# A change to a kernel

A Trainium2 kernel in raw Bass. Each change is traced through the code before it is run; then its result is given, and at the end why.

## The inputs

The reference program's inputs, by name, type and shape:

~~~text
x: float32 [3125, 128]
src: int32 [100000]
dst: int32 [100000]
L0_gnn_Wl0: float32 [128, 256]
L0_gnn_bl0: float32 [256]
L0_gnn_Wr0: float32 [128, 256]
L0_gnn_Wl1: float32 [256, 128]
L0_gnn_bl1: float32 [128]
L0_gnn_Wr1: float32 [256, 128]
L0_gnn_scale0: float32 []
L0_gnn_scale1: float32 []
L1_gnn_in_W: float32 [128, 128]
L1_gnn_in_b: float32 [128]
L1_gnn_dn_W: float32 [3, 128, 128]
L1_gnn_dn_b: float32 [3, 128]
L1_gnn_dn_g: float32 [3, 128]
L1_gnn_dn_beta: float32 [3, 128]
L1_gnn_pool_w: float32 [3, 128]
L1_gnn_bot_W: float32 [128, 128]
L1_gnn_bot_b: float32 [128]
L1_gnn_up_W: float32 [3, 256, 128]
L1_gnn_up_b: float32 [3, 128]
L1_gnn_up_g: float32 [3, 128]
L1_gnn_up_beta: float32 [3, 128]
L1_gnn_out_W: float32 [128, 128]
L1_gnn_out_b: float32 [128]
~~~

## The kernel

This version passes the check below. Parts that the changes do not touch are left out, as marked.

~~~python
from contextlib import ExitStack
import concourse.bass as bass
from concourse import mybir
ALU = mybir.AluOpType
ACT = mybir.ActivationFunctionType
AX = mybir.AxisListType
F32 = mybir.dt.float32
F16 = mybir.dt.float16
BF16 = mybir.dt.bfloat16
FP8 = mybir.dt.float8e4
I32 = mybir.dt.int32
U32 = mybir.dt.uint32
P = 128
NODES, FEAT, EDGES = 3125, 128, 100000
TILES = -(-NODES // P)
TAIL = NODES - (TILES - 1) * P
PAD = TILES * P
BLOCKS = 7
BLOCK = 448
COLS = BLOCKS * BLOCK
assert NODES <= COLS <= PAD
WIN = 8
WINDOWS = COLS // WIN
SLOTS = 384
CHUNKS = SLOTS // P
GRAIN = 32
ROWS = (EDGES - SLOTS) // GRAIN + 1
GROUPS = 4
KEYS = TILES * WIN
CHUNK_DESTS = ((0, 6), (0, WIN), (5, WIN))
LATE_WINDOWS = (NODES - 1) // WIN
BATCH = 8
BATCHES = WINDOWS // BATCH
PAIRS = WINDOWS // 2
BATCH_PAIRS = BATCH // 2
HOT_STEPS = 1 + CHUNKS
BUILD_BANKS = 6
COUNT = 0.125
MOST = 15 * COUNT
BLOCK_BATCHES = BLOCK // (BATCH * WIN)
FIRST_SUMS = 6
SUMS_PER_PAIR = 2
CHECKS = -(-BATCHES // 2)
CHECK_LAG = BATCH_PAIRS * BLOCK_BATCHES + 4
EP, EC = 125, 800
DMA = 16
GEN_STEPS = EC + TILES
SUMS = [("agg", 0), ("agg", 1), ("agg", 2), ("deg", 0), ("agg", 3), ("agg", 4), ("deg", 1), ("agg", 5), ("deg", 2),
        ("agg", 6), ("deg", 3)] + [("agg", u) for u in range(7, 12)]
LEVEL_NODES = (NODES, NODES // 2, NODES // 4, NODES // 8)
CONVS = (("in", 0, 0, 1, None), ("dn", 0, 1, 1, 0), ("dn", 1, 2, 1, 1), ("dn", 2, 3, 1, 2), ("bot", 3, 4, 1, None),
         ("up", 2, 5, 2, 0), ("up", 1, 7, 2, 1), ("up", 0, 9, 2, 2), ("out", 0, 11, 1, None))
W_SLOTS = 12
POOLED = (2, 3, 4)
UNSCALED = (1, 5)
FIRST_UNIT = 3
V_IN_B, V_DN_B, V_DN_G, V_DN_BETA, V_POOL, V_BOT_B, V_UP_B, V_UP_G, V_UP_BETA, V_OUT_B = 0, 1, 4, 7, 10, 13, 14, 17, 20, 23
V_ROWS = 24
HALF = 12 * P
UNIT_SCALE = 8192.0
RSQRT_MAGIC = 1597463007.0
GROUPS4 = [(t, min(4, TILES - t)) for t in range(0, TILES, 4)]
GROUPS2 = [(t, min(2, TILES - t)) for t in range(0, TILES, 2)]
TANH_CLAMP = 7.99881172180175781
BELOW_1 = 1.0 - 2.0 ** -24
TANH_P = (-2.76076847742355e-16, 2.00018790482477e-13, -8.60467152213735e-11, 5.12229709037114e-08,
          1.48572235717979e-05, 6.37261928875436e-04, 4.89352455891786e-03)
TANH_Q = (1.19825839466702e-06, 1.18534705686654e-04, 2.26843463243900e-03, 4.89352518554385e-03)
FAN = 16
WHOLE_STEPS = (4096, 256, 16, 1)
INDEX_STEPS = WHOLE_STEPS[1:]
def score_keys(level):
    return [(2 * level + half, WHOLE_STEPS) for half in range(2)]
def tie_keys(level):
    return [k for lv in range(level - 1, -1, -1) for k in score_keys(lv)] + [(6, INDEX_STEPS)]
def gnn_kernel(nc, a, out):
    with ExitStack() as ctx:
        def sb(name, shape, dt):
            return ctx.enter_context(nc.sbuf_tensor(name, shape, dt))
        def sem(name):
            return ctx.enter_context(nc.semaphore(name))
        def dram(name, shape, dt):
            return nc.dram_tensor(name, shape, dt, kind="Internal").ap()
        last_row = dram("last_row", (EDGES // GRAIN,), F32)
        src_table = dram("src_table", (ROWS, SLOTS), I32)
        dst_table = dram("dst_table", (ROWS, SLOTS), I32)
        dk_dram = dram("dk_dram", (4, 2 * TILES, P), F32)
        xs_dram = dram("xs_dram", (3, P, PAD), F32)
        gen_table = {n: dram(f"gen_table{n}", (PAD, n), F16) for n in (256, 512)}
        adj = sb("adj", [P, TILES * PAD], FP8)
        region1 = sb("region1", [P, 6400], F32)
        region2 = sb("region2", [P, 6400], F32)
        region3 = sb("region3", [P, 6400], F32)
        ident = sb("ident", [P, P], F32)
        iota_lo = sb("iota_lo", [P, P, 2], BF16)
        iota_key = sb("iota_key", [P, KEYS, 2], BF16)
        win_base = sb("win_base", [P, GROUPS], F32)
        row_f = sb("row_f", [P, GROUPS], F32)
        row_i = sb("row_i", [P, GROUPS], U32)
        uncovered = sb("uncovered", [P, 2 * GROUPS], F32)
        chunk2_dest = sb("chunk2_dest", [P, GROUPS], F32)
        parts = sb("parts", [P, 6400], F32)
        nodebuf = sb("nodebuf", [P, PAD], F32)
        weights = sb("weights", [P, W_SLOTS, P], F32)
        scales = sb("scales", [P, 2], F32)
        vec_rows = sb("vec_rows", [V_ROWS, P], F32)
        vecs = sb("vecs", [P, V_ROWS], F32)
# ... lines 108 to 111 left out
        bn = sb("bn", [P, 10], F32)
        block_sums = sb("block_sums", [P, BLOCKS], F32)
        tiny = sb("tiny", [P, 12, TILES], F32)
        dcol = sb("dcol", [P, 4, 2, TILES], F32)
# ... lines 116 to 139 left out
        def halves(level):
            return (0, HALF), (HALF, NODES if level == 0 else COLS)
        def tiles(ap):
            return ap.rearrange("p (t f) -> p t f", t=TILES)
        def per_node(col, n=FEAT):
            return col.rearrange("p (t o) -> p t o", o=1).broadcast_to((P, TILES, n))
# ... lines 146 to 164 left out
        d_all = region1[:, PAD:PAD + COLS]
        k_all = region3[:, 0:COLS]
        abs_w = parts[:, 3200:3200 + W_SLOTS * P].rearrange("p (s f) -> p s f", s=W_SLOTS)
        diag_fits = region1[:, 4800:4800 + 7 * P].rearrange("p (n f) -> p n f", n=7)
# ... lines 169 to 171 left out
        last_all = region1[:, 1024:1024 + EDGES // GRAIN]
        compared = region2[:, 0:EDGES // GRAIN]
        edge_src = region2[:, 3200:3200 + GROUPS * SLOTS].bitcast(I32).rearrange("p (g s) -> p g s", g=GROUPS)
        edge_dst = region2[:, 4800:4800 + GROUPS * SLOTS].bitcast(I32).rearrange("p (g s) -> p g s", g=GROUPS)
        work = [region1[:, 4352 + SLOTS * k:4352 + SLOTS * (k + 1)] for k in range(4)]
        lo_rows = region2[:, 0:GROUPS * SLOTS].rearrange("p (g s) -> p g s", g=GROUPS)
        key_rows = region2[:, 1600:1600 + GROUPS * SLOTS].rearrange("p (g s) -> p g s", g=GROUPS)
        by_edge = region1[:, 0:CHUNKS * 512].bitcast(BF16).rearrange("p (k b c w) -> p k b c w", k=2, c=CHUNKS, w=BATCH)
        hot_lo = region3[:, 0:2 * CHUNKS * BATCH * 64].bitcast(BF16).rearrange(
            "p (r c j n i) -> p r c j n i", r=2, c=CHUNKS, j=BATCH_PAIRS, i=2)
        hot_key = region1[:, 1600:1600 + 2 * CHUNKS * BATCH * KEYS // 2].bitcast(BF16).rearrange(
            "p (r c j n i) -> p r c j n i", r=2, c=CHUNKS, j=BATCH_PAIRS, i=2)
        loops = region3[:, 3100:3100 + P]
        excess_junk = parts[:, 3200:3200 + TILES * BATCH * WIN].bitcast(BF16).rearrange("p (t n) -> p t n", t=TILES)
        adj_words = adj[:, :].bitcast(U32).rearrange("p (t n) -> p t n", t=TILES)
        psum = ctx.enter_context(nc.psum_tensor("psum", [P, 8, 512], F32))
        edges_in = sem("edges_in")
        table_in = sem("table_in")
        last_picked = sem("last_picked")
        last_out = sem("last_out")
        last_back = sem("last_back")
        pool_step = sem("pool_step")
        consts_ready = sem("consts_ready")
        rows_known = sem("rows_known")
        gathered = [sem(f"gathered{g}") for g in range(GROUPS)]
        keyed = sem("keyed")
        turned = sem("turned")
        by_edge_ready = sem("by_edge_ready")
        dve_step = sem("dve_step")
        hot_ready = sem("hot_ready")
        pair_done = sem("pair_done")
        bank_free = sem("bank_free")
        loops_ready = sem("loops_ready")
        excess_ready = sem("excess_ready")
        sums0_done = sem("sums0_done")
        sums0_out = sem("sums0_out")
        adj_placed = sem("adj_placed")
        adj_ready = sem("adj_ready")
        pads_zeroed = sem("pads_zeroed")
        x_in = sem("x_in")
        weights_in = sem("weights_in")
        vec_turned = sem("vec_turned")
        abs_ready = sem("abs_ready")
        bound_ready = sem("bound_ready")
        diag_ready = sem("diag_ready")
        row_ready = sem("row_ready")
        centered = sem("centered")
        squared = sem("squared")
        h0_ready = sem("h0_ready")
        h0_squared = sem("h0_squared")
# ... lines 222 to 280 left out
        gen_table_out = sem("gen_table_out")
        gen_ids_in = sem("gen_ids_in")
        gen_rows_in = [sem(f"gen_rows_in{n}") for n in range(len(SUMS))]
        gen_ids_ready = sem("gen_ids_ready")
        gen_hot_ready = sem("gen_hot_ready")
        gen_used = sem("gen_used")
        gen_summed = sem("gen_summed")
        gen_degrees_back = sem("gen_degrees_back")
        block = ctx.enter_context(nc.Block())
        N_WEIGHTS = 15
        def chunk_keys(pair):
            return [(0 if pair >= LATE_WINDOWS // 2 else j0 * TILES, j1 * TILES) for j0, j1 in CHUNK_DESTS]
        loop_parts = [sum(-(-(c + 1) * BLOCK // P) - c * BLOCK // P for c in range(b + 1)) for b in range(BLOCKS)]
        def row_of(vector):
            return vector.rearrange("(o n) -> o n", o=1)
        def load_x(eng, signal):
            whole = (TILES - 1) * P
            eng.dma_start(nodebuf[:, 0:whole].rearrange("p (t f) -> p t f", f=FEAT),
                          a["x"][0:whole, :].rearrange("(t p) f -> p t f", p=P)).then_inc(signal, DMA)
            eng.dma_start(nodebuf[0:TAIL, whole:PAD], a["x"][whole:NODES, :]).then_inc(signal, DMA)
        @block.sync
        def _(sp):
            sp.dma_start(dst_in, a["dst"].rearrange("(p c) -> p c", p=EP)).then_inc(edges_in, DMA)
            sp.wait_ge(last_picked, 1)
            sp.dma_start(last_row.rearrange("(p c) -> p c", p=EP), last_in).then_inc(last_out, DMA)
# ... lines 306 to 315 left out
            for i, (kind, level, slot, slots, norm) in enumerate(CONVS):
# ... lines 317 to 325 left out
                if i == 0 or CONVS[i - 1][1] != level:
                    if i == 0:
                        sp.wait_ge(proj_done, 2 * TILES)
                    sp.wait_ge(blocks_out, BLOCKS * (FIRST_UNIT + i))
                    sp.dma_start(d_all, row[0:1, 0:COLS].broadcast_to((P, COLS))).then_inc(db_in, DMA)
                    if level > 0:
# ... lines 332 to 343 left out
        def _(pool):
            pool.memset(ident[:], 0.0).then_inc(pool_step, 1)
            pool.wait_ge(pool_step, 1)
            pool.affine_select(out=ident[:], in_=ident[:], compare_op=ALU.not_equal, fill=1.0, base=0,
                               pattern=[[-1, P]], channel_multiplier=1).then_inc(consts_ready, 1)
            pool.iota(win_base[:], pattern=[[P * WIN, GROUPS]], base=0, channel_multiplier=WIN,
                      allow_small_or_imprecise_dtypes=True).then_inc(consts_ready, 1)
            pool.iota(iota_lo[:], pattern=[[1, P], [0, 2]], base=0, channel_multiplier=0,
                      allow_small_or_imprecise_dtypes=True).then_inc(consts_ready, 1)
            pool.iota(iota_key[:], pattern=[[1, KEYS], [0, 2]], base=0, channel_multiplier=0,
                      allow_small_or_imprecise_dtypes=True).then_inc(consts_ready, 1)
            pool.memset(ones[:], 1.0).then_inc(consts_ready, 1)
            pool.memset(below_full[:], -MOST).then_inc(consts_ready, 1)
            for n, step in enumerate(WHOLE_STEPS):
                pool.iota(steps_iota[:, n, :], pattern=[[step, FAN]], base=-sum(WHOLE_STEPS[:n]), channel_multiplier=0,
                          allow_small_or_imprecise_dtypes=True).then_inc(consts_ready, 1)
            pool.iota(keys[:, 6, :], pattern=[[-P, TILES]], base=4095, channel_multiplier=-1,
                      allow_small_or_imprecise_dtypes=True).then_inc(consts_ready, 1)
            pool.memset(adj_words[:, :, COLS // 4:PAD // 4], 0).then_inc(adj_placed, 1)
            pool.wait_ge(rows_known, 1)
            pool.wait_ge(table_in, 4 * DMA)
            for g in range(GROUPS):
                for rows, table in ((edge_src, src_table), (edge_dst, dst_table)):
                    pool.indirect_dma_start(out=rows[:, g, :], out_offset=None, in_=table,
                                            in_offset=bass.IndirectOffsetOnAxis(ap=row_i[:, g:g + 1], axis=0)
                                            ).then_inc(gathered[g], DMA)
            pool.wait_ge(loops_ready, 1)
            for b in range(BLOCKS):
                pool.wait_ge(bank_free, BUILD_BANKS + BATCH_PAIRS * BLOCK_BATCHES * (b + 1))
                for t in range(b * BLOCK // P, -(-(b + 1) * BLOCK // P)):
                    c0, c1 = max(t * P, b * BLOCK), min((t + 1) * P, (b + 1) * BLOCK)
                    diag = adj[:, t * PAD + c0:t * PAD + c1]
                    pool.tensor_tensor(diag, diag, loops[:, c0 - t * P:c1 - t * P], ALU.add, saturate=False).then_inc(adj_ready, 1)
            pool.wait_ge(flag_ready, 1)
            general = pool.value_load(flag[0:1, 0:1], min_val=0, max_val=1)
            with pool.If(general > 0):
                pool.wait_ge(sums0_out, BLOCKS)
                pool.iota(gen_cols, pattern=[[1, COLS]], base=0, channel_multiplier=0,
                          allow_small_or_imprecise_dtypes=True).then_inc(gen_const, 1)
                pool.iota(gen_nodes, pattern=[[P, TILES]], base=0, channel_multiplier=1,
                          allow_small_or_imprecise_dtypes=True).then_inc(gen_const, 1)
                pool.memset(gen_kept[:, :, P:2 * P], 0.0).then_inc(gen_const, 1)
                pool.wait_ge(gen_const, 3)
                for ids, edges in ((gen_all_src, a["src"]), (gen_all_dst, a["dst"])):
                    pool.dma_start(ids[0:EP, :], edges.rearrange("(p c) -> p c", p=EP)).then_inc(gen_ids_in, DMA)
                pool.wait_ge(gen_ids_in, 2 * DMA)
                tables = 0
                for n, (what, which) in enumerate(SUMS):
# ... lines 392 to 413 left out
                    def self_loops(t):
                        pool.tensor_scalar(gen_hot, gen_cols, gen_nodes[:, t:t + 1], COUNT, ALU.is_equal, ALU.mult).then_inc(gen_hot_ready, 1)
                    self_loops(0)
                    with pool.Fori(0, EC) as c:
# ... lines 418 to 432 left out
        def _(dve):
            steps = [0]
            def step(ins):
                ins.then_inc(dve_step, 1)
                steps[0] += 1
                dve.wait_ge(dve_step, steps[0])
            def rsqrt(to, of, half):
                v = nc.vector
                step(v.tensor_scalar(half.bitcast(I32), of.bitcast(I32), 1, None, ALU.logical_shift_right))
                step(v.tensor_scalar(to.bitcast(I32), half.bitcast(I32), -1.0, RSQRT_MAGIC, ALU.mult, ALU.add))
                for _ in range(3):
                    step(v.tensor_tensor(half, to, to, ALU.mult))
                    step(v.scalar_tensor_tensor(half, half, -0.5, of, ALU.mult, ALU.mult))
                    step(v.scalar_tensor_tensor(to, half, 1.5, to, ALU.add, ALU.mult))
            def inverse_norms(inv, norm, squares_sum):
                half = tiny[:, 11, :]
                step(nc.vector.tensor_scalar(norm, squares_sum, 1e-30, None, ALU.max))
                rsqrt(inv, norm, half)
                step(nc.vector.tensor_scalar(inv, inv, 1e12, None, ALU.min))
                step(nc.vector.tensor_tensor(norm, squares_sum, inv, ALU.mult))
            def layernorm(src, to, junk, n):
                total, inv = tiny[:, 0, :], tiny[:, 1, :]
                step(nc.vector.tensor_reduce(total, tiles(src), AX.X, ALU.add))
                step(nc.vector.tensor_scalar(total, total, -1.0 / FEAT, None, ALU.mult))
                nc.vector.tensor_tensor(tiles(src), tiles(src), per_node(total), ALU.add).then_inc(centered, 1)
                dve.wait_ge(centered, n)
                dve.wait_ge(squared, n)
                step(nc.vector.tensor_reduce(total, tiles(junk), AX.X, ALU.add))
                step(nc.vector.tensor_scalar(total, total, 1.0 / FEAT, 1e-5, ALU.mult, ALU.add))
                rsqrt(inv, total, tiny[:, 11, :])
                return nc.vector.scalar_tensor_tensor(tiles(to), tiles(src), 0.0, per_node(inv), ALU.max, ALU.mult)
            def fit_powers(c0, c1, psum_cols):
                bits = bn[:, 0:1] if c1 - c0 == 1 else tiny[:, 10, 0:c1 - c0]
                f, u = fit[:, c0:c1], unfit[:, c0:c1]
                step(nc.vector.tensor_scalar(bits, psum_cols, 2.0 ** -100, None, ALU.max))
                step(nc.vector.tensor_scalar(bits.bitcast(I32), bits.bitcast(I32), 0x7F800000, None, ALU.bitwise_and))
                step(nc.vector.tensor_scalar(f.bitcast(I32), bits.bitcast(I32), -1.0, float(268 << 23), ALU.mult, ALU.add))
                step(nc.vector.tensor_scalar(u.bitcast(I32), f.bitcast(I32), -1.0, float(254 + 3 << 23), ALU.mult, ALU.add))
            fixed = [i for i in range(len(CONVS)) if i not in UNSCALED]
            fitted = [0]
            def fit_weights(i):
                _, _, slot, slots, _ = CONVS[i]
                fitted[0] += 1
                nc.vector.tensor_scalar(diag_fit, ident[:], fit[:, i:i + 1], None, ALU.mult).then_inc(diag_ready, 1)
                dve.wait_ge(row_ready, fitted[0] - len(fixed) + 1)
                w = weights[:, slot:slot + slots, :]
                row = psum[:, 7:8, 0:P].broadcast_to((P, slots, P))
                nc.vector.tensor_tensor(w, w, row, ALU.mult).then_inc(weights_fit, 1)
                dve.wait_ge(weights_fit, fitted[0])
# ... lines 482 to 486 left out
            for g in range(GROUPS):
                step(nc.vector.tensor_scalar(compared, last_all, win_base[:, g:g + 1], 0.0, ALU.is_lt, ALU.add,
                                             accum_out=row_f[:, g:g + 1]))
            nc.vector.tensor_scalar(row_i[:], row_f[:], float(ROWS - 1), None, ALU.min).then_inc(rows_known, 1)
            dve.wait_ge(x_in, 2 * DMA)
            layernorm(nodebuf[:], nodebuf[:], region3[:, 0:PAD], 1).then_inc(h0_ready, 1)
            dve.wait_ge(h0_squared, 1)
            step(nc.vector.tensor_reduce(tiny[:, 2, :], tiles(region3[:, 0:PAD]), AX.X, ALU.add))
            norm0 = tiny[:, 3, :]
            inverse_norms(tiny[:, 4, :], norm0, tiny[:, 2, :])
            step(nc.vector.tensor_scalar(tiny[:, 4, :], tiny[:, 4, :], UNIT_SCALE, None, ALU.mult))
            nc.vector.tensor_tensor(tiles(region3[:, PAD:2 * PAD]), tiles(nodebuf[:]), per_node(tiny[:, 4, :]), ALU.mult).then_inc(scaled0, 1)
            dve.wait_ge(hi0_ready, 1)
            nc.vector.tensor_tensor(parts0[:, :, 1, :], tiles(region3[:, PAD:2 * PAD]), parts0[:, :, 0, :], ALU.subtract).then_inc(parts0_ready, 1)
            dve.wait_ge(parts0_ready, 1)
            step(nc.vector.tensor_scalar(chunk2_dest[:], win_base[:], float(LATE_WINDOWS * WIN), float(CHUNK_DESTS[2][0]),
                                         ALU.is_lt, ALU.mult))
            for g in range(GROUPS):
# ... lines 505 to 510 left out
                step(nc.vector.tensor_scalar(loc, edge_dst[:, g, :], win_base[:, g:g + 1], None, ALU.subtract))
                nc.vector.tensor_copy(lo_rows[:, g, :], low)
                nc.vector.tensor_scalar(late[:, 0:P], loc[:, 0:P], float(CHUNK_DESTS[0][1]), None, ALU.is_ge)
                step(nc.vector.tensor_scalar(late[:, P:SLOTS], loc[:, P:SLOTS], float(WIN), None, ALU.is_ge))
                for n, (s0, s1, first_dest) in enumerate(((0, 2 * P, 0.0), (2 * P, SLOTS, chunk2_dest[:, g:g + 1]))):
                    step(nc.vector.scalar_tensor_tensor(outside[:, s0:s1], loc[:, s0:s1], first_dest, late[:, s0:s1],
                                                        ALU.is_lt, ALU.max, accum_out=uncovered[:, 2 * g + n:2 * g + n + 1]))
                step(nc.vector.scalar_tensor_tensor(loc, loc, float(TILES), high, ALU.mult, ALU.add))
                nc.vector.scalar_tensor_tensor(loc, outside, 4096.0, loc, ALU.mult, ALU.max).then_inc(keyed, 1)
            dve.wait_ge(vec_turned, 1)
            step(nc.vector.tensor_copy(vecs[:], psum[:, 7, 0:V_ROWS]))
            dve.wait_ge(by_edge_ready, 2 * GROUPS)
            nc.vector.tensor_scalar(loops, ident[:], COUNT, None, ALU.mult).then_inc(loops_ready, 1)
            for b in range(BATCHES):
                r, late = b % 2, b == BATCHES - 1
                if b >= 2:
                    dve.wait_ge(pair_done, (b - 1) * BATCH_PAIRS)
                lo_of = by_edge[:, 0, b].rearrange("p c (j i) -> p (c j) i", i=2)
                nc.vector.tensor_tensor(hot_lo[:, r].rearrange("p c j n i -> p (c j) n i"),
                                        iota_lo[:].rearrange("p (o n) i -> p o n i", o=1).broadcast_to((P, CHUNKS * BATCH_PAIRS, P, 2)),
                                        lo_of.rearrange("p q (o i) -> p q o i", o=1).broadcast_to((P, CHUNKS * BATCH_PAIRS, P, 2)),
                                        ALU.is_equal).then_inc(hot_ready, 1)
                for c in range(CHUNKS):
                    k0, k1 = chunk_keys(BATCH_PAIRS * b + (BATCH_PAIRS - 1 if late else 0))[c]
                    key_of = by_edge[:, 1, b, c].rearrange("p (j o i) -> p j o i", o=1, i=2)
                    nc.vector.tensor_tensor(hot_key[:, r, c, :, k0:k1, :],
                                            iota_key[:, k0:k1, :].rearrange("p (o n) i -> p o n i", o=1).broadcast_to((P, BATCH_PAIRS, k1 - k0, 2)),
                                            key_of.broadcast_to((P, BATCH_PAIRS, k1 - k0, 2)),
                                            ALU.is_equal).then_inc(hot_ready, 1)
            def general_degrees(level):
                dve.wait_ge(gen_summed, level + 1)
                if level > 0:
                    dve.wait_ge(deg_ready, level)
                nc.vector.memset(gen_degrees[:, COLS:PAD], 1.0).then_inc(gen_degrees_back, 1)
                for b in range(BLOCKS):
                    nc.vector.tensor_copy(gen_degrees[:, b * BLOCK:(b + 1) * BLOCK], psum[:, b, 0:BLOCK]).then_inc(gen_degrees_back, 1)
                dve.wait_ge(gen_degrees_back, (BLOCKS + 1) * (level + 1))
            def degrees(level, by_edges):
                if by_edges:
# ... lines 550 to 561 left out
            def blocks_of(unit, b0, b1, take):
                for b in range(b0, b1):
                    if b in (0, 4):
                        dve.wait_ge(agg_half, 2 * unit + (1 if b == 0 else 2))
                    take(b).then_inc(blocks_out, 1)
            def first_agg(to):
                return lambda b: nc.vector.tensor_scalar(to[:, b * BLOCK:(b + 1) * BLOCK], psum[:, b, 0:BLOCK],
                                                         1.0 / (UNIT_SCALE * COUNT), None, ALU.mult)
            def project(layer, width, bias, factor, to):
                for t in range(TILES):
                    m = layer * TILES + t
                    dve.wait_ge(proj_ready, m + 1)
                    tmp = proj_tmp[:, t % 2, 0:width]
                    step(nc.vector.tensor_tensor(tmp, psum[:, t % 4, 256:256 + width], bias[:], ALU.add))
                    nc.vector.scalar_tensor_tensor(to[:, t, :], psum[:, t % 4, 0:width], factor[:, t:t + 1], tmp,
                                                   ALU.mult, ALU.add).then_inc(proj_done, 1)
                    if layer == 0 and t > 0:
                        positive_squares(t - 1)
                if layer == 0:
                    positive_squares(TILES - 1)
            def positive_squares(t):
                dve.wait_ge(proj_done, t + 1)
                nc.vector.scalar_tensor_tensor(junk1[:, t, :], out0[:, t, :], 0.0, out0[:, t, :], ALU.max, ALU.mult,
                                               accum_out=tiny[:, 9, t:t + 1]).then_inc(h1_squared, 1)
            def agg_factor(layer, norm):
                dve.wait_ge(norm_ready, layer + 1)
                factor, other, total = tiny[:, 5, :], tiny[:, 6, :], tiny[:, 7, :]
                step(nc.vector.tensor_copy(total, psum[:, 7, 0:TILES]))
                inverse_norms(factor, other, total)
                step(nc.vector.tensor_scalar(factor, factor, scales[:, layer:layer + 1], None, ALU.mult))
                step(nc.vector.tensor_tensor(factor, factor, norm, ALU.mult))
                return factor
# ... lines 594 to 598 left out
            step(nc.vector.tensor_scalar(search[:, 19:20], psum[:, 0, 481:482], 0.0, None, ALU.is_gt))
            nc.vector.tensor_tensor(flag[:], search[:, 18:19], search[:, 19:20], ALU.max).then_inc(flag_ready, 1)
            dve.wait_ge(flag_ready, 1)
            general = dve.value_load(flag[0:1, 0:1], min_val=0, max_val=1)
            def layers(by_edges):
# ... lines 604 to 628 left out
                for n, i in enumerate(fixed):
                    nc.vector.tensor_scalar(diag_fits[:, n, :], ident[:], fit[:, i:i + 1], None, ALU.mult).then_inc(diag_ready, 1)
                if by_edges:
                    blocks_of(0, 4, BLOCKS, first_agg(agg0t))
                else:
                    dve.wait_ge(sums0_out, BLOCKS)
                    dve.sem_inc(blocks_out, BLOCKS)
                dve.wait_ge(row_ready, 1)
# ... lines 637 to 743 left out
                    def total(ins):
                        ins.then_inc(totals_in, 1)
                        totals[0] += 1
                        dve.wait_ge(totals_out, totals[0])
# ... lines 748 to 754 left out
                        def tie_link(ins):
                            ins.then_inc(tie_step[level], 1)
                            tie_counts[0] += 1
                            dve.wait_ge(tie_step[level], tie_counts[0])
                        def tie_total(ins):
                            ins.then_inc(tie_in[level], 1)
                            tie_counts[1] += 1
                            dve.wait_ge(tie_out[level], tie_counts[1])
# ... lines 763 to 768 left out
                for i, (kind, level, slot, slots, norm) in enumerate(CONVS):
# ... lines 770 to 783 left out
                    for t in range(TILES if i not in POOLED else 0):
                        dve.wait_ge(hi_ready, TILES * i + min(t - t % 4 + 4, TILES))
                        v.scalar_tensor_tensor(parts0[:, t, 1, :], psum[:, 4 + t // 4 % 4, (t % 4) * P:(t % 4 + 1) * P],
                                               dcol[:, level, 0, t:t + 1], parts0[:, t, 0, :], ALU.mult, ALU.subtract
# ... lines 788 to 796 left out
                    blocks_of(unit, 0, BLOCKS, lambda b: v.scalar_tensor_tensor(
                        agg_t[:, b * BLOCK:(b + 1) * BLOCK], psum[:, b, 0:BLOCK], unfit[:, i:i + 1], d_all[:, b * BLOCK:(b + 1) * BLOCK],
                        ALU.mult, ALU.mult, accum_out=block_sums[:, b:b + 1]))
                    dve.wait_ge(blocks_out, BLOCKS * (unit + 1))
                    real = agg_t[:, 0:NODES] if level == 0 else agg_t[:, 0:COLS]
                    kept = k_all
# ... lines 803 to 812 left out
                    else:
# ... lines 814 to 818 left out
                        for c0, c1 in halves(level):
                            if level == 0:
                                v.tensor_scalar(agg_t[:, c0:c1], agg_t[:, c0:c1], minus_mean, None, ALU.add).then_inc(v_centered, 1)
                            else:
                                v.scalar_tensor_tensor(agg_t[:, c0:c1], agg_t[:, c0:c1], minus_mean, kept[:, c0:c1],
# ... lines 824 to 853 left out
        def _(act):
# ... lines 855 to 867 left out
            act.wait_ge(centered, 1)
            nc.scalar.activation(region3[:, 0:PAD], nodebuf[:], ACT.Square).then_inc(squared, 1)
            act.wait_ge(h0_ready, 1)
            nc.scalar.activation(region3[:, 0:PAD], nodebuf[:], ACT.Square).then_inc(h0_squared, 1)
            act.wait_ge(scaled0, 1)
            nc.scalar.activation(parts0[:, :, 0, :], tiles(region3[:, PAD:2 * PAD]), ACT.Copy).then_inc(hi0_ready, 1)
            act.wait_ge(parts0_ready, 1)
            act.dma_start(wl0[:], a["L0_gnn_Wl0"]).then_inc(w2_ready, DMA)
# ... lines 876 to 882 left out
            for g in range(GROUPS):
                for k in range(2):
                    act.wait_ge(turned, 2 * g + k + 1)
                    n = P // BATCH
                    nc.scalar.activation(by_edge[:, k, g * n:(g + 1) * n],
                                         psum[:, 2 * (g % 2) + k, 0:CHUNKS * P].rearrange("p (c b w) -> p b c w", c=CHUNKS, w=BATCH),
                                         ACT.Copy).then_inc(by_edge_ready, 1)
            for g, (t0, n) in enumerate(GROUPS4):
                act.wait_ge(h0_turned, g + 1)
                nc.scalar.activation(h0t[:, t0 * P:(t0 + n) * P], psum[:, g % 4, 0:n * P], ACT.Copy).then_inc(h0t_ready, 1)
            act.sem_inc(bank_free, BUILD_BANKS)
            adj_dests = adj[:, :].rearrange("p (t n) -> p t n", t=TILES)
            def count_excess(n):
                c0, c1 = 2 * n * BATCH * WIN, min(2 * (n + 1) * BATCH * WIN, COLS)
                act.wait_ge(adj_ready, loop_parts[(c1 - 1) // BLOCK])
                if n > 0:
                    act.wait_ge(excess_ready, n)
                nc.scalar.activation(excess_junk[:, :, 0:c1 - c0], adj_dests[:, :, c0:c1], ACT.Relu,
                                     bias=below_full[:], accum_out=excess[:, n:n + 1]).then_inc(excess_ready, 1)
            def first_sums(b):
                act.wait_ge(sums0_done, b + 1)
                nc.scalar.activation(agg0t[:, b * BLOCK:(b + 1) * BLOCK], psum[:, 6 + b % 2, 0:BLOCK], ACT.Copy,
                                     scale=1.0 / (UNIT_SCALE * COUNT)).then_inc(sums0_out, 1)
            for q in range(PAIRS):
                act.wait_ge(pair_done, q + 1)
                nc.scalar.activation(adj_dests[:, :, 2 * WIN * q:2 * WIN * (q + 1)],
                                     psum[:, q % BUILD_BANKS, 0:2 * KEYS].rearrange("p (j t) -> p t j", t=TILES),
                                     ACT.Copy, scale=COUNT, saturate=False).then_inc(bank_free, 1)
                b, at = divmod(q - 2 * BATCH_PAIRS * BLOCK_BATCHES - FIRST_SUMS, BATCH_PAIRS * BLOCK_BATCHES)
                if b >= 0 and at == 0:
                    first_sums(b)
                n, at = divmod(q + 1 - 2 * BATCH_PAIRS - CHECK_LAG, 2 * BATCH_PAIRS)
                if n >= 0 and at == 0:
                    count_excess(n)
# ... lines 917 to 920 left out
            first_sums(BLOCKS - 1)
            act.wait_ge(blocks_out, BLOCKS)
            act.wait_ge(agg_zeroed, 1)
            nc.scalar.activation(squares, agg0t, ACT.Square).then_inc(sq_ready, 1)
# ... lines 925 to 929 left out
            for t in range(TILES):
                act.wait_ge(h1_ready, t // 2 + 1)
                nc.scalar.activation(parts1[:, t, 0, :], out0[:, t, :], ACT.Copy, scale=tiny[:, 4, t:t + 1]).then_inc(hi1_ready, 1)
                if t % 2 or t == TILES - 1:
# ... lines 934 to 936 left out
                    nc.scalar.activation(h1t[:, :, t0 * P:(t0 + n) * P],
                                         psum[:, g % 4, 0:2 * n * P].rearrange("p (m n) -> p m n", m=2), ACT.Copy).then_inc(h1t_ready, 1)
            act.wait_ge(blocks_out, 3 * BLOCKS)
            act.wait_ge(agg_zeroed, 3)
            nc.scalar.activation(squares1, agg1t, ACT.Square).then_inc(sq_ready, 1)
# ... lines 942 to 952 left out
            for i, (kind, level, slot, slots, norm) in enumerate(CONVS):
# ... lines 954 to 966 left out
                if norm is not None:
                    normed += 1
                    for h, (c0, c1) in enumerate(halves(level)):
                        act.wait_ge(v_centered, 2 * normed - 1 + h)
                        nc.scalar.activation(squares[:, c0:c1], agg_t[:, c0:c1], ACT.Square, accum_out=bn[:, 5 + h:6 + h]).then_inc(v_squared, 1)
                    act.wait_ge(coef_ready, normed)
                    if kind == "dn" and level > 0:
# ... lines 974 to 978 left out
        def input_bound(pe, i):
            _, _, slot, slots, _ = CONVS[i]
            for k in range(slots):
                last = pe.matmul(psum[:, 7, 16 + i:17 + i], abs_w[:, slot + k, :], bounds[:, slot + k:slot + k + 1],
                                 start=(k == 0), stop=(k == slots - 1))
            return last
        def fit_row(pe, n):
            pe.wait_ge(diag_ready, n + 1)
            pe.matmul(psum[:, 7, 0:P], ones[:], diag_fit, start=True, stop=True).then_inc(row_ready, 1)
        @block.tensor
        def _(pe):
            pe.wait_ge(consts_ready, 11)
            for g in range(GROUPS):
                pe.wait_ge(keyed, g + 1)
                for k, rows in enumerate((lo_rows, key_rows)):
                    if g >= 2:
                        pe.wait_ge(by_edge_ready, 2 * (g - 2) + k + 1)
                    for c in range(CHUNKS):
                        last = pe.transpose(psum[:, 2 * (g % 2) + k, c * P:(c + 1) * P], rows[:, g, c * P:(c + 1) * P], ident[:])
                    last.then_inc(turned, 1)
            for g, (t0, n) in enumerate(GROUPS4):
                pe.wait_ge(by_edge_ready, 2 * GROUPS)
                if g >= 4:
                    pe.wait_ge(h0t_ready, g - 3)
                for t in range(t0, t0 + n):
                    last = pe.transpose(psum[:, g % 4, (t - t0) * P:(t - t0 + 1) * P], nodebuf[:, t * P:(t + 1) * P], ident[:])
                last.then_inc(h0_turned, 1)
            pe.wait_ge(h0t_ready, len(GROUPS4))
            pe.wait_ge(weights_in, N_WEIGHTS * DMA)
            pe.transpose(psum[:, 7, 0:V_ROWS], vec_rows[:], ident[0:V_ROWS, 0:V_ROWS]).then_inc(vec_turned, 1)
            pe.wait_ge(parts0_ready, 1)
            block_pairs = BATCH_PAIRS * BLOCK_BATCHES
            def first_sums(b, n0, n1):
                if n0 == 0:
                    pe.wait_ge(adj_placed, 1)
                    pe.wait_ge(adj_ready, loop_parts[b])
                    if b >= 2:
                        pe.wait_ge(sums0_out, b - 1)
                for n in range(n0, n1):
                    t, k = n // 2, n % 2
                    last = pe.matmul(psum[:, 6 + b % 2, 0:BLOCK], parts0[:, t, k, :],
                                     adj[:, t * PAD + b * BLOCK:t * PAD + (b + 1) * BLOCK], start=(n == 0), stop=(n == 2 * TILES - 1))
                if n1 == 2 * TILES:
                    last.then_inc(sums0_done, 1)
            pe.wait_ge(vec_turned, 1)
            sums = 0
            for q in range(PAIRS):
                b, j = q // BATCH_PAIRS, q % BATCH_PAIRS
                r = b % 2
                if j == 0:
                    pe.wait_ge(hot_ready, HOT_STEPS * (b + 1))
                pe.wait_ge(bank_free, q + 1)
                for i in range(2):
                    for n, c in enumerate((1, 0, 2)):
                        k0, k1 = chunk_keys(q)[c]
                        last = pe.matmul(psum[:, q % BUILD_BANKS, i * KEYS + k0:i * KEYS + k1], hot_lo[:, r, c, j, :, i],
                                         hot_key[:, r, c, j, k0:k1, i], start=(n == 0), stop=(n == CHUNKS - 1))
                last.then_inc(pair_done, 1)
                b, at = divmod(q - block_pairs - FIRST_SUMS, block_pairs)
                if b >= 0 and at < TILES:
                    first_sums(b, SUMS_PER_PAIR * at, SUMS_PER_PAIR * (at + 1))
                    sums = b * 2 * TILES + SUMS_PER_PAIR * (at + 1)
            first_sums(BLOCKS - 2, sums - (BLOCKS - 2) * 2 * TILES, 2 * TILES)
            def general_sum(n, weight, rows):
                first = n * GEN_STEPS
                def products(lhs, k_rows, begin, end):
                    for k in range(len(lhs)):
                        for b in range(BLOCKS):
                            last = pe.matmul(psum[:, b, 0:BLOCK], lhs[k], gen_hot[0:k_rows, b * BLOCK:(b + 1) * BLOCK],
                                             start=begin and k == 0, stop=end and k == len(lhs) - 1)
                    last.then_inc(gen_used, 1)
                    return last
                pe.wait_ge(gen_hot_ready, first + 1)
                products(weight(0), P, True, False)
                with pe.Fori(0, EC) as c:
                    pe.wait_ge(gen_hot_ready, c + (first + 2))
# ... lines 1055 to 1059 left out
            def edge_aggregate(unit, weight, ready, first, products=None):
                for g in range(3, len(GROUPS4) if products else 0):
                    products(g)
                if unit > 0:
                    pe.wait_ge(blocks_out, BLOCKS * unit)
                if ready is not None:
                    pe.wait_ge(ready, first + TILES - 1)
# ... lines 1067 to 1072 left out
            def bound_all():
                pe.wait_ge(abs_ready, 1)
                pe.matmul(psum[:, 7, 32:35], ones[:], search[:, 0:3], start=True, stop=True)
                for i in range(len(CONVS)):
                    bound = input_bound(pe, i)
                bound.then_inc(bound_ready, 1)
            def fast_aggregate(unit, weight, ready, first, products=None):
                for half, (b0, b1) in enumerate(((0, 4), (4, BLOCKS))):
                    if unit > 0:
                        pe.wait_ge(blocks_out, BLOCKS * (unit - 1) + (4 if half == 0 else BLOCKS))
                    for t in range(TILES):
                        if half == 0 and ready is not None:
# ... lines 1085 to 1093 left out
            def row_norms(pairs):
                for t in range(TILES):
                    for m, sq in enumerate(pairs):
                        last = pe.matmul(psum[:, 7, t:t + 1], sq[:, t * P:(t + 1) * P], ones[:, 0:1],
                                         start=(m == 0), stop=(m == len(pairs) - 1))
                last.then_inc(norm_ready, 1)
            def project(layer, sums, rows, wl, wr, width):
                for t in range(TILES):
                    m = layer * TILES + t
                    if t >= 4:
                        pe.wait_ge(proj_done, m - 3)
                    for col, lhs, w in ((0, sums, wl), (256, rows, wr)):
                        for k in range(len(lhs)):
                            last = pe.matmul(psum[:, t % 4, col:col + width], lhs[k][:, t * P:(t + 1) * P], w[k],
                                             start=(k == 0), stop=(k == len(lhs) - 1))
                    last.then_inc(proj_ready, 1)
            def degree_sums(level, by_edges):
                pe.wait_ge(kept_ready, level + 1)
                if by_edges:
# ... lines 1113 to 1120 left out
                    pe.sem_inc(gen_summed, 1)
                    pe.wait_ge(gen_degrees_back, (BLOCKS + 1) * (level + 1))
                    for t in range(TILES):
                        last = pe.matmul(psum[:, 7, t:t + 1], gen_degrees[0:1, t * P:(t + 1) * P], ones[0:1, 0:1], start=True, stop=True)
                    last.then_inc(deg_ready, 1)
                else:
                    for d in range(TILES):
                        for t in range(TILES):
                            last = pe.matmul(psum[:, 7, d:d + 1], adj[:, t * PAD + d * P:t * PAD + (d + 1) * P], kept16[:, t:t + 1],
                                             start=(t == 0), stop=(t == TILES - 1))
                    last.then_inc(deg_ready, 1)
            def turn_degrees(level):
                pe.wait_ge(dk_ready, level + 1)
                pe.transpose(psum[0:2 * TILES, 7, P:2 * P], dcol[:, level].rearrange("p v t -> p (v t)"), ident[:]).then_inc(dk_turned, 1)
            pe.wait_ge(bank_free, BUILD_BANKS + PAIRS)
            pe.wait_ge(flag_sums_in, 1)
            pe.matmul(psum[:, 0, 480:482], ones[:], search[:, 16:18], start=True, stop=True).then_inc(flag_sums_out, 1)
            first_sums(BLOCKS - 1, 0, 2 * TILES)
            pe.wait_ge(flag_ready, 1)
            general = pe.value_load(flag[0:1, 0:1], min_val=0, max_val=1)
            def layers(by_edges):
                aggregate = edge_aggregate if by_edges else fast_aggregate
                pe.wait_ge(sums0_out, BLOCKS)
                bound_all()
                if by_edges:
                    aggregate(0, lambda t, k: parts0[:, t, k, :], None, 0)
                else:
                    pe.sem_inc(agg_half, 2)
                fixed = len(CONVS) - len(UNSCALED)
                pe.wait_ge(blocks_out, 4)
                pe.wait_ge(diag_ready, fixed)
                for n in range(fixed):
                    last = pe.matmul(psum[:, n // 4, n % 4 * P:(n % 4 + 1) * P], ones[:], diag_fits[:, n, :], start=True, stop=True)
                last.then_inc(row_ready, 1)
                pe.wait_ge(sq_ready, 1)
                row_norms([squares])
                pe.wait_ge(blocks_out, BLOCKS)
                pe.wait_ge(w2_ready, 8 * DMA)
                pe.wait_ge(weights_fit, fixed)
# ... lines 1160 to 1187 left out
                for i, (kind, level, slot, slots, norm) in enumerate(CONVS):
# ... lines 1189 to 1192 left out
                    else:
                        pe.wait_ge(xt_half, sum(c[4] is not None for c in CONVS[:i]))
                    rest = i > 0 and CONVS[i - 1][4] is not None
                    if i in POOLED:
# ... lines 1197 to 1204 left out
                        for r, n in enumerate(rounds):
                            totals += 1
                            pe.wait_ge(totals_in, totals)
                            pe.matmul(psum[:, 7, 0:n], ones[:], search[:, 16:16 + n], start=True, stop=True).then_inc(totals_out, 1)
                            if 1 <= r <= len(GROUPS4):
                                g = r - 1
# ... lines 1211 to 1217 left out
                        with pe.If(tied > 0):
                            rounds = [n for _, steps in tie_keys(level - 1) for n in [FAN] * len(steps) + [2]]
                            for r, n in enumerate(rounds):
                                pe.wait_ge(tie_in[level - 1], r + 1)
                                pe.matmul(psum[:, 7, 0:n], ones[:], search[:, 16:16 + n], start=True, stop=True).then_inc(tie_out[level - 1], 1)
                        degree_sums(level, by_edges)
                        turn_degrees(level)
                    if i in UNSCALED:
# ... lines 1226 to 1228 left out
                        fit_row(pe, len(CONVS) - len(UNSCALED) + n)
                    pe.wait_ge(dkrows_ready, max(c[1] for c in CONVS[:i + 1]) + 1)
                    if kind == "up":
                        up += 1
                        pe.wait_ge(xs_in, DMA * up)
                    pe.wait_ge(weights_fit, len(CONVS) - len(UNSCALED) + sum(u <= i for u in UNSCALED))
                    inputs = [nodes_t, skip_t][:slots]
                    waited = [not rest]
                    def products(g):
                        t0, n = GROUPS4[g]
                        if g >= 4:
                            pe.wait_ge(lo_ready, TILES * i + 4 * (g - 3))
                        for t in range(t0, t0 + n):
                            if t * P == HALF and not waited[0]:
                                pe.wait_ge(xt_ready, i)
                                waited[0] = True
                            for k, x in enumerate(inputs):
                                last = pe.matmul(psum[:, 4 + g % 4, (t - t0) * P:(t - t0 + 1) * P], x[:, t * P:(t + 1) * P],
                                                 weights[:, slot + k, :], start=(k == 0), stop=(k == slots - 1))
                        last.then_inc(hw_ready, 1)
# ... lines 1249 to 1262 left out
_INS = ["x", "src", "dst", "L0_gnn_Wl0", "L0_gnn_bl0", "L0_gnn_Wr0", "L0_gnn_Wl1", "L0_gnn_bl1", "L0_gnn_Wr1",
# ... lines 1264 to 1266 left out
def kernel(**inputs):
# ... lines 1268 to 1272 left out
    for name in _INS:
        x = np.ascontiguousarray(inputs[name]).reshape(inputs[name].shape or (1,))
        arrays["in_" + name] = x
        args[name] = nc.dram_tensor("in_" + name, x.shape, mybir.dt.from_np(x.dtype), kind="ExternalInput").ap()
    out = nc.dram_tensor("out", (NODES, FEAT), F32, kind="ExternalOutput").ap()
# ... lines 1278 to 1280 left out
~~~

## The check

Each version is built for the chip and then run in the instruction-level simulator with its race detector on. The run must end, and the outputs must be finite and agree with the reference within bounds. A version can fail by a data race, a semaphore race, a deadlock, NaN or inf, wrong values, a read of memory that it has not written, or a refusal by the build. The simulator fills memory that was never written with NaN and refuses most reads of bytes that still belong to an earlier tile.

## Change 1, to the kernel above

~~~diff
--- before.py
+++ after.py
@@ -38,10 +38,10 @@
 COUNT = 0.125
 MOST = 15 * COUNT
 BLOCK_BATCHES = BLOCK // (BATCH * WIN)
-FIRST_SUMS = 6
+FIRST_SUMS = 4
 SUMS_PER_PAIR = 2
 CHECKS = -(-BATCHES // 2)
-CHECK_LAG = BATCH_PAIRS * BLOCK_BATCHES + 4
+CHECK_LAG = 4
 EP, EC = 125, 800
 DMA = 16
 GEN_STEPS = EC + TILES
@@ -92,6 +92,7 @@
         region2 = sb("region2", [P, 6400], F32)
         region3 = sb("region3", [P, 6400], F32)
         ident = sb("ident", [P, P], F32)
+        ident16 = sb("ident16", [P, P], BF16)
         iota_lo = sb("iota_lo", [P, P, 2], BF16)
         iota_key = sb("iota_key", [P, KEYS, 2], BF16)
         win_base = sb("win_base", [P, GROUPS], F32)
@@ -181,7 +182,6 @@
             "p (r c j n i) -> p r c j n i", r=2, c=CHUNKS, j=BATCH_PAIRS, i=2)
         hot_key = region1[:, 1600:1600 + 2 * CHUNKS * BATCH * KEYS // 2].bitcast(BF16).rearrange(
             "p (r c j n i) -> p r c j n i", r=2, c=CHUNKS, j=BATCH_PAIRS, i=2)
-        loops = region3[:, 3100:3100 + P]
         excess_junk = parts[:, 3200:3200 + TILES * BATCH * WIN].bitcast(BF16).rearrange("p (t n) -> p t n", t=TILES)
         adj_words = adj[:, :].bitcast(U32).rearrange("p (t n) -> p t n", t=TILES)
         psum = ctx.enter_context(nc.psum_tensor("psum", [P, 8, 512], F32))
@@ -201,12 +201,11 @@
         hot_ready = sem("hot_ready")
         pair_done = sem("pair_done")
         bank_free = sem("bank_free")
-        loops_ready = sem("loops_ready")
+        ident16_ready = sem("ident16_ready")
         excess_ready = sem("excess_ready")
         sums0_done = sem("sums0_done")
         sums0_out = sem("sums0_out")
         adj_placed = sem("adj_placed")
-        adj_ready = sem("adj_ready")
         pads_zeroed = sem("pads_zeroed")
         x_in = sem("x_in")
         weights_in = sem("weights_in")
@@ -290,7 +289,6 @@
         N_WEIGHTS = 15
         def chunk_keys(pair):
             return [(0 if pair >= LATE_WINDOWS // 2 else j0 * TILES, j1 * TILES) for j0, j1 in CHUNK_DESTS]
-        loop_parts = [sum(-(-(c + 1) * BLOCK // P) - c * BLOCK // P for c in range(b + 1)) for b in range(BLOCKS)]
         def row_of(vector):
             return vector.rearrange("(o n) -> o n", o=1)
         def load_x(eng, signal):
@@ -367,13 +365,6 @@
                     pool.indirect_dma_start(out=rows[:, g, :], out_offset=None, in_=table,
                                             in_offset=bass.IndirectOffsetOnAxis(ap=row_i[:, g:g + 1], axis=0)
                                             ).then_inc(gathered[g], DMA)
-            pool.wait_ge(loops_ready, 1)
-            for b in range(BLOCKS):
-                pool.wait_ge(bank_free, BUILD_BANKS + BATCH_PAIRS * BLOCK_BATCHES * (b + 1))
-                for t in range(b * BLOCK // P, -(-(b + 1) * BLOCK // P)):
-                    c0, c1 = max(t * P, b * BLOCK), min((t + 1) * P, (b + 1) * BLOCK)
-                    diag = adj[:, t * PAD + c0:t * PAD + c1]
-                    pool.tensor_tensor(diag, diag, loops[:, c0 - t * P:c1 - t * P], ALU.add, saturate=False).then_inc(adj_ready, 1)
             pool.wait_ge(flag_ready, 1)
             general = pool.value_load(flag[0:1, 0:1], min_val=0, max_val=1)
             with pool.If(general > 0):
@@ -520,7 +511,7 @@
             dve.wait_ge(vec_turned, 1)
             step(nc.vector.tensor_copy(vecs[:], psum[:, 7, 0:V_ROWS]))
             dve.wait_ge(by_edge_ready, 2 * GROUPS)
-            nc.vector.tensor_scalar(loops, ident[:], COUNT, None, ALU.mult).then_inc(loops_ready, 1)
+            nc.vector.tensor_copy(ident16[:], ident[:]).then_inc(ident16_ready, 1)
             for b in range(BATCHES):
                 r, late = b % 2, b == BATCHES - 1
                 if b >= 2:
@@ -894,7 +885,7 @@
             adj_dests = adj[:, :].rearrange("p (t n) -> p t n", t=TILES)
             def count_excess(n):
                 c0, c1 = 2 * n * BATCH * WIN, min(2 * (n + 1) * BATCH * WIN, COLS)
-                act.wait_ge(adj_ready, loop_parts[(c1 - 1) // BLOCK])
+                act.wait_ge(bank_free, BUILD_BANKS + c1 // (2 * WIN))
                 if n > 0:
                     act.wait_ge(excess_ready, n)
                 nc.scalar.activation(excess_junk[:, :, 0:c1 - c0], adj_dests[:, :, c0:c1], ACT.Relu,
@@ -1010,8 +1001,7 @@
             block_pairs = BATCH_PAIRS * BLOCK_BATCHES
             def first_sums(b, n0, n1):
                 if n0 == 0:
-                    pe.wait_ge(adj_placed, 1)
-                    pe.wait_ge(adj_ready, loop_parts[b])
+                    pe.wait_ge(bank_free, BUILD_BANKS + block_pairs * (b + 1))
                     if b >= 2:
                         pe.wait_ge(sums0_out, b - 1)
                 for n in range(n0, n1):
@@ -1021,6 +1011,8 @@
                 if n1 == 2 * TILES:
                     last.then_inc(sums0_done, 1)
             pe.wait_ge(vec_turned, 1)
+            pe.wait_ge(ident16_ready, 1)
+            pe.wait_ge(adj_placed, 1)
             sums = 0
             for q in range(PAIRS):
                 b, j = q // BATCH_PAIRS, q % BATCH_PAIRS
@@ -1031,8 +1023,11 @@
                 for i in range(2):
                     for n, c in enumerate((1, 0, 2)):
                         k0, k1 = chunk_keys(q)[c]
-                        last = pe.matmul(psum[:, q % BUILD_BANKS, i * KEYS + k0:i * KEYS + k1], hot_lo[:, r, c, j, :, i],
-                                         hot_key[:, r, c, j, k0:k1, i], start=(n == 0), stop=(n == CHUNKS - 1))
+                        pe.matmul(psum[:, q % BUILD_BANKS, i * KEYS + k0:i * KEYS + k1], hot_lo[:, r, c, j, :, i],
+                                         hot_key[:, r, c, j, k0:k1, i], start=(n == 0), stop=False)
+                    t, at = divmod(WIN * (2 * q + i), P)
+                    loops = psum[:, q % BUILD_BANKS, i * KEYS:(i + 1) * KEYS].rearrange("p (j t) -> p j t", t=TILES)[:, :, t]
+                    last = pe.matmul(loops, ident16[:], ident16[:, at:at + WIN], start=False, stop=True)
                 last.then_inc(pair_done, 1)
                 b, at = divmod(q - block_pairs - FIRST_SUMS, block_pairs)
                 if b >= 0 and at < TILES:
@@ -1132,10 +1127,10 @@
             def turn_degrees(level):
                 pe.wait_ge(dk_ready, level + 1)
                 pe.transpose(psum[0:2 * TILES, 7, P:2 * P], dcol[:, level].rearrange("p v t -> p (v t)"), ident[:]).then_inc(dk_turned, 1)
-            pe.wait_ge(bank_free, BUILD_BANKS + PAIRS)
+            first_sums(BLOCKS - 1, 0, TILES)
             pe.wait_ge(flag_sums_in, 1)
             pe.matmul(psum[:, 0, 480:482], ones[:], search[:, 16:18], start=True, stop=True).then_inc(flag_sums_out, 1)
-            first_sums(BLOCKS - 1, 0, 2 * TILES)
+            first_sums(BLOCKS - 1, TILES, 2 * TILES)
             pe.wait_ge(flag_ready, 1)
             general = pe.value_load(flag[0:1, 0:1], min_val=0, max_val=1)
             def layers(by_edges):
~~~

### Trace

1. The hunks, in order.
 - `FIRST_SUMS` goes 6→4 and `CHECK_LAG` 32→4. Both set where PE and ACT place sums and checks.
 - New SBUF tensor `ident16`, bf16 [128,128], 256 B per partition.
 - The view `loops` (region3 3100:3228) is removed.
 - Semaphores `loops_ready` and `adj_ready` go; `ident16_ready` comes.
 - `loop_parts` is removed.
 - Pool's diagonal adds into `adj` are removed, with their waits on `loops_ready` and `bank_free`.
 - DVE writes `ident16` instead of `loops`.
 - `count_excess` and PE `first_sums` now wait on `bank_free`; the `adj_placed` wait moves ahead of the pair loop.
 - Each window gets a fourth matmul, with strided output in banks 0-5.
 - The tail splits block 6's sums around the flag matmul in bank 0.

2. Constants. BLOCKS=7, COLS=3136, WINDOWS=392, BATCHES=49, PAIRS=196, TILES=25, KEYS=200, BATCH_PAIRS=4, BLOCK_BATCHES=7, so `block_pairs`=28. One block of 448 columns is 28 pairs of 16 destinations. CHECKS=25.

3. Does the new matmul hit the right cells? The key is `loc*TILES+high`, so column j*25+t is destination j and source tile t, with the partition as the source's low part. For window w=2q+i, `t, at = divmod(8w,128)`.
 - q=0, i=0: t=0, at=0. The output is columns 0,25,…,175, and `ident16.T @ ident16[:, 0:8]` puts 1 at partition j, column 25j.
 - q=98, i=1: w=197, 8w=1576, t=12, at=40.
 - q=195, i=1: w=391, 8w=3128, t=24, at=56; the slice 56:64 is inside 128.

 The copy's `scale=COUNT` then makes each 1 into 0.125, the amount the old `loops` held. The old adds also ran to column 3136, so padding nodes 3125..3135 get the same self loops. Values agree.

4. Does accumulation hold? Order per window is chunk 1, 0, 2, then the loop matmul. Chunk 1 has `(0, WIN)`, so it writes all 200 columns with `start=True` and every bit there is set. The later three add. For i=1, `start=True` clears the whole bank's bits, as the Trainium skill's PSUM page says; window 0's four matmuls are already issued and TensorE matmuls complete in program order, so its data stays and nothing more is added to it. Only bits are cleared, not data. `stop=True` covers just eight columns, but last_mm has no effect on accumulation by that page; in the old code the closing chunk 2 likewise covered only columns 125..199 before `LATE_WINDOWS`.

5. Operand legality. Both inputs are bf16 in SBUF from partition 0, K=128, M=128, N=8; the fp32 output steps 25 elements inside one bank: the highest column is 200+7*25+24=399, below 512. Legal, though slower for its stride.

6. Who writes `ident16` before PE reads it? `nc.vector.tensor_copy(ident16[:], ident[:]).then_inc(ident16_ready, 1)`, and PE does `pe.wait_ge(ident16_ready, 1)` before the loop. DVE's read of `ident` follows `dve.wait_ge(by_edge_ready, 2 * GROUPS)`, which descends from PE transposes after `consts_ready` 11. DVE's wait depends on PE transposes issued earlier than the new wait, so there is no cycle. `adj_placed` comes from Pool's early memset, before its waits on `rows_known`; it is not blocked by PE.

7. What did the removed waits protect? `adj_ready` stood for copies plus diagonals. Now ACT alone writes columns 0..3135. `first_sums(b)` waits `BUILD_BANKS + 28*(b+1)`: b=0 needs 34, i.e. 6+28 copies, exactly pairs 0..27. b=6 needs 202, all 196. ACT is a FIFO and increments `bank_free` on each copy. Columns read by block b are 448b..448b+447, exactly those pairs. Ordered.

8. Could the pair loop stall? PE enters sums b=0 at q=32, after issuing pair 32. The 28 copies need `pair_done` 28, already issued. It does two products per pair for 25 pairs, finishing at q=56. ACT waits `sums0_done` 1 after its copy q=60 (56+4), later than that. For b=2 PE starts at q=88 and needs `sums0_out` 1, given by ACT at q=60. For b=5 PE starts at q=172 and needs `sums0_out` 4; ACT's first_sums(3) is at q=144. ACT's first_sums(4) at q=172 needs block 4, finished by PE at q=168. No cycle.

9. Last trips. At q=195, divmod(163,28)=(5,23), so `sums`=250+48=298. The following `first_sums(5, 48, 50)` does the two remaining products and increments `sums0_done`. ACT's loop at q=195 gives divmod(135,28)=(4,23); blocks 0..4 were evacuated, as before (4,21).

10. Checks with the shorter lag. `q + 1 - 8 - 4` divisible by 8: n=0 at q=11, n=23 at q=195. The wait is 6+8(n+1): 14 for n=0, while 12 copies precede, so it closes. n=24 has c1=3136 and wait 202. The old loop reached n=19, and the rest came from left-out lines 917-920. Whether these derive their start from `CHECK_LAG` is not printed; this stays open and is not used as a fault.

11. Does starting checks at q=11 instead of 39 overwrite anything? `excess_junk` is parts 3200:4800. By pair 11, `hot_ready` has passed, so DVE's earlier scratch is complete. The only printed overlap is `abs_w`, used by `bound_all` after the flag. Successive checks wait on `excess_ready`. Views in lines 146-164 are unseen.

12. The tail. `first_sums(6, 0, 25)` has n0=0, so it waits 202 and `sums0_out` 5. That 202 equals the removed `BUILD_BANKS + PAIRS`, so bank 0 is evacuated before the flag matmul. Block 6 uses bank 6; its last tenant, block 4, is out at `sums0_out` 5. The flag's `start=True` touches bank 0 only, so the open group in bank 6 keeps its bits. The second call 25..50 covers n=25 (t=12, k=1) through 49, with no wait and one `sums0_done`. The flag's inputs come from checks, which need copies, not block 6.

13. Pool's remaining path goes straight to `pool.wait_ge(flag_ready, 1)` and touches `gen_cols` only after `sums0_out` 7. No early overwrite follows from the dropped waits.

14. Rounding. Counts reach fp8 once instead of twice; up to 15 eighths is exact, and larger ones still exceed `MOST` and raise the flag. Does the race on `pair_done` change? It moved onto the new final matmul, so hot buffers are held until all reads finish.

15. SBUF. The printed tensors sum to about 206,000 B of the about 208 KiB usable; others are left out, so the total cannot be formed. Growth is 256 B.

16. Weighing. No fault follows from the printed lines. The riskiest new access is PE's read of `adj` without the Pool step, closed by `pe.wait_ge(bank_free, BUILD_BANKS + block_pairs * (b + 1))`. Residual doubt lies in the space total and lines 917-920. The forecast is that the version passes.

Verdict before the run: it passes the check (chance of passing: 87 in 100).

### Result

The version passed the check.

## Why change 1 passed

A near version failed with a data race:

~~~text
RaceCondition: Single-core race (core 0)
READ(adj) without proper synchronization with prior op WRITE(adj) which is Pool instruction #18, but this READ is only synchronized with Pool instructions through #17.
Prior Instruction I-138 :  PL Memset out=[dt.uint32@adj_set+784:[[20000, 128], [800, 25], [1, 16]]] mode=Const constant=0  update:S[adj_placed]++1
Current Instruction I-19347 :  PE Matmult out=[dt.float32@psum_set+3608:[[4096, 128], [1, 1]]] in=[dt.bfloat16@kept16_set:[[25, 128], [1, 1]], dt.float8e4@adj_set+3072:[[80000, 128], [1, 128]]] start_tensor_calc=True stop_tensor_calc=False tile_size=(128, 128) tile_position=(0, 0) 
~~~

From that version to this one:

~~~diff
--- before.py
+++ after.py
@@ -1013,4 +1013,5 @@
             pe.wait_ge(vec_turned, 1)
             pe.wait_ge(ident16_ready, 1)
+            pe.wait_ge(adj_placed, 1)
             sums = 0
             for q in range(PAIRS):
~~~

The easiest place to break was the padding columns of `adj`. Pool zeroes `adj_words[:, :, COLS // 4:PAD // 4]`, bytes 3136 to 3199 of each tile's row, and signals `adj_placed`. Before the change, PE waited on `adj_placed` at the start of each block's `first_sums`; the change removes that wait together with `adj_ready`. The replacement, `bank_free`, counts ACT's work and says nothing about Pool's memset.

`first_sums` itself reads only columns 0 to 3135, so it does not need the memset. A later reader does: `degree_sums` multiplies `adj[:, t * PAD + d * P:t * PAD + (d + 1) * P]`, and at d=24 that covers columns 3072 to 3199. The passing version keeps `pe.wait_ge(adj_placed, 1)` once, before the pair loop, which orders every later PE read after the memset.

The near version lacks exactly that line. Its message pairs the Pool memset at `adj_set+784` (word 784, byte 3136) with a PE matmul reading `adj_set+3072`, 128 wide, against `kept16_set`: the d=24, t=0 product. The message says the read is synchronized with Pool only through #17, while the memset is #18. The rule, from the message: a cross-engine read must be ordered after the write, by a wait that covers it.

On a chip. No chip run of this version is shown, and a pass in the simulator leaves that open.

The trace in hindsight. The forecast was right. Step 6 notes the moved `adj_placed` wait but only asks whether it deadlocks; step 7 closes the reads of `first_sums`, which need no padding. No step names the reader that needs the wait, the `kept16` product in `degree_sums`, though that line is printed. Step 16's "riskiest new access" is therefore not the one the near run exposes.

Step 9's "blocks 0..4 were evacuated, as before (4,21)" holds: with FIRST_SUMS 6 the old value is 195-56-6=133, divmod 28 = (4,21), so the count stands.

The pass settles step 10's doubt about the left-out check loop and step 15's space total for the simulator and build. Step 11 rested partly on unseen views.

To carry over. When waits on one producer are replaced by waits on another, list every later reader of the first producer's bytes, including padding columns read elsewhere on that engine, and find the wait that still covers each.
